# A change to a kernel

A Trainium2 kernel in raw Bass. Each change is traced through the code before it is run; then its result is given, and at the end why.

## The inputs

From the reference program:

~~~python
kernel_name = 'mk_gnn_preln_d2_gnn_r32_39b532'
~~~

The reference program's inputs, by name, type and shape:

~~~text
x: float32 [50000, 256]
src: int32 [25000]
dst: int32 [25000]
edge_attr_10: float32 [25000, 10]
edge_attr_4: float32 [25000, 4]
L0_gnn_w_00_0: float32 [64, 64]
L0_gnn_w_11_0: float32 [64, 64]
L0_gnn_w_01_1: float32 [64, 64]
L0_gnn_w_10_1: float32 [64, 64]
L0_gnn_fc_w1: float32 [10, 64]
L0_gnn_fc_w2: float32 [64, 1]
L1_gnn_W: float32 [8, 256, 32]
L1_gnn_a: float32 [8, 64]
~~~

## The kernel

This version passes the check below. Parts that the changes do not touch are left out, as marked.

~~~python
from contextlib import ExitStack
import numpy as np
import concourse.bass as bass
from concourse import mybir
P = 128
NODES, EDGES, FEAT = 50000, 25000, 256
MUL = 64
HEADS, HID = 8, 32
HIDDEN = 64
TILES = -(-EDGES // P)
EPAD = TILES * P
G = 4
NG = TILES // G
HALF = TILES // 2
GE = G * P
UW = 4 * P
HW = HID + 1
FW = HEADS * HW
# ... lines 19 to 23 left out
LEN_IN = 10
# ... lines 25 to 28 left out
D = 5
DK = 4
R3 = 3
Q = 112
# ... lines 33 to 36 left out
SK = S2 + HEADS
NB = SK // HEADS - 1
BATCH = 3
BATCHES = -(-NG // BATCH)
# ... lines 41 to 46 stand in the diff
COPY_SLOTS = 2
COPIES = NODES // COPY_ROWS
COPY_ROUNDS = COPIES // COPY_SLOTS
assert TILES % G == 0 and COPY_ROWS % COPY_RUN == 0 and COPIES * COPY_ROWS == NODES and 2 * Q * Q == EPAD
W_SCALE = float(1.0 / np.sqrt(2.0 * MUL) * 1.679177 / np.sqrt(64.0) / np.sqrt(16.0))
W_SCALE_11 = float(W_SCALE / np.sqrt(3.0))
RADIAL_SCALE = float(1.0 / np.sqrt(10.0))
# ... lines 54 to 57 left out
I32 = mybir.dt.int32
def wait_past(eng, sem, value):
    if value > 0:
        eng.wait_ge(sem, value)
# ... lines 62 to 74 left out
def tile_cols(u):
    return slice(u * P, (u + 1) * P)
def load_exp_and_ln(nc, act):
    act.add_instruction(mybir.InstLoadActFuncSet(name=nc.get_next_instruction_name(), act_func_set_id=EXP_LN_SET, ins=[], outs=[]))
class Shared:
    pass
def load_lens(eng, sh, lens, done):
# ... lines 82 to 88 stand in the diff
    for k in range(3):
        eng.dma_start(sh.seen[:, k], padded[k:k + EPAD].rearrange("(h q p) -> q h p", h=2, p=P)).then_inc(done, 16)
def load_sources(eng, sh, src, done):
    for h in range(2):
        half = src[h * HALF * P:(h + 1) * HALF * P]
        eng.dma_start(sh.src_seen[:, h], half.rearrange("(q p) -> q p", p=P)).then_inc(done, 16)
def load_ranked(eng, sh, padded, done):
    for k in range(2):
        eng.dma_start(sh.ranked[:, 1, k], padded[1 + k:1 + k + EPAD].rearrange("(h q p) -> q h p", h=2, p=Q)).then_inc(done, 16)
        eng.dma_start(sh.ranked[1:Q, 0, k, 0], padded[1 + k:1 + k + (Q - 1) * Q].rearrange("(q p) -> q p", p=Q)).then_inc(done, 16)
        eng.dma_start(sh.ranked[:, 0, k, 1], padded[1 + k + (Q - 1) * Q:1 + k + (2 * Q - 1) * Q].rearrange("(q p) -> q p", p=Q)).then_inc(done, 16)
def load_group_nodes(eng, sh, padded, done):
    first = padded[1:1 + EPAD].rearrange("(g e) -> g e", e=GE)[:, 0]
    eng.dma_start(sh.group_row[:], first.unsqueeze(0), allow_slow_non_contiguous=True).then_inc(done, 16)
    eng.dma_start(sh.group_node[:], first.unsqueeze(1), allow_slow_non_contiguous=True).then_inc(done, 16)
def order_edges(nc, io, sh):
    PARTS = 4
    PART = EPAD // PARTS
    with ExitStack() as ctx:
        sb = lambda name, shape, dt=F32: ctx.enter_context(nc.sbuf_tensor(f"order_{name}", shape, dt))
        sem = lambda name: ctx.enter_context(nc.semaphore(f"order_{name}"))
# ... lines 110 to 112 left out
        ones = sb("ones", [HALF, 1])
        unsorted = sb("unsorted", [1, 1], I32)
# ... lines 115 to 122 stand in the diff
        rank = sb("rank", [P, 1], I32)
        record = sb("record", [P, RECORD], I32)
        checked = sem("checked")
        counted = sem("counted")
# ... lines 127 to 133 stand in the diff
        ranked = sem("ranked")
        sent = sem("sent")
        table_full = sem("table_full")
        working = sem("working")
        reloaded = sem("reloaded")
# ... lines 139 to 145 left out
        def _(sp):
            load_rows(sp, sh, io.dst, sh.rows_seen)
# ... lines 148 to 163 stand in the diff
                    sp.dma_start(record[:, 0:1], io.src[edges].unsqueeze(1)).then_inc(record_in, 16)
                    sp.dma_start(record[:, 1:2], io.dst[later].unsqueeze(1)).then_inc(record_in, 16)
                    sp.dma_start(record[:, 2:6].bitcast(F32), io.attr_rows[edges]).then_inc(record_in, 16)
                    sp.dma_start(record[:, 6:RECORD].bitcast(F32), io.lens_rows[edges]).then_inc(record_in, 16)
# ... lines 168 to 210 stand in the diff
            pool.iota(sh.place_i[:], [[0, 2], [1, P]], base=0, channel_multiplier=0).then_inc(sh.made, 1)
            pool.memset(sh.w_dst[:], 0.0).then_inc(sh.made, 1)
            pool.iota(sh.edge[:], [[P, TILES]], base=0, channel_multiplier=1).then_inc(sh.made, 1)
            pool.iota(sh.rank_i[:], [[1, Q]], base=1 + int(RANKED), channel_multiplier=0).then_inc(sh.made, 1)
            pool.memset(lower[:], 1.0).then_inc(lower_made, 1)
            pool.wait_ge(lower_made, 2)
            pool.wait_ge(sh.made, 6)
            pool.affine_select(out=lower[:], in_=lower[:], compare_op=ALU.is_gt, fill=0.0, base=0,
                               pattern=[[-1, P]], channel_multiplier=1).then_inc(lower_made, 1)
            pool.affine_select(out=sh.ident[:], in_=sh.ident[:], compare_op=ALU.not_equal, fill=1.0, base=0,
                               pattern=[[-1, P]], channel_multiplier=1).then_inc(sh.made, 1)
            with pool.If(is_unsorted(pool)):
# ... lines 223 to 227 left out
                pool.wait_ge(sent, 16 * TILES)
# ... lines 229 to 237 left out
        def _(dve):
            steps = [0]
            def chain(ins):
# ... lines 241 to 251 stand in the diff
            dve.tensor_reduce(fell[:], falls[:], AX_X, ALU.add).then_inc(checked, 1)
            dve.wait_ge(counted, 1)
            dve.tensor_copy(unsorted[:], sh.psum[0:1, 0, 0:1]).then_inc(flag_set, 1)
            with dve.If(is_unsorted(dve)):
# ... lines 256 to 263 stand in the diff
                    mine = own[:, bass.ds(t, 1)]
                    tile = twice[:, bass.ds(t * P, P)]
                    for c in range(PARTS):
                        dve.tensor_scalar(compared[:], twice[:, c * PART:(c + 1) * PART], mine, 0.0, ALU.is_lt, ALU.add,
                                          accum_out=counts[:, c:c + 1]).then_inc(dve_step, 1)
                        wait_apart(dve, ticks, dve_step, t * STEPS + 3 + c)
                    dve.scalar_tensor_tensor(compared[:, 0:P], tile, mine, lower[:], ALU.is_equal, ALU.mult).then_inc(dve_step, 1)
                    wait_apart(dve, ticks, dve_step, t * STEPS + 3 + PARTS)
                    dve.tensor_reduce(counts[:, PARTS:PARTS + 1], compared[:, 0:P], AX_X, ALU.add).then_inc(dve_step, 1)
                    wait_apart(dve, ticks, dve_step, t * STEPS + 4 + PARTS)
                    dve.tensor_reduce(rank_f[:], counts[:], AX_X, ALU.add).then_inc(dve_step, 1)
                    wait_apart(dve, ticks, dve_step, t * STEPS + 5 + PARTS)
                    dve.tensor_scalar(tile, tile, -1.0, None, ALU.add).then_inc(dve_step, 1)
# ... lines 277 to 283 left out
        sb = lambda part, shape: ctx.enter_context(nc.sbuf_tensor(f"{name}_{part}", shape, F32))
        sem = lambda part: ctx.enter_context(nc.semaphore(f"{name}_{part}"))
# ... lines 286 to 294 left out
        self.rstd = sb("rstd", [P, kept, G])
# ... lines 296 to 303 left out
def statistics(dve, ln, g, rows, mean_read):
    q = g % ln.depth
    for u in range(G):
        last = dve.bn_stats(ln.parts[:, q, u], rows[:, u])
# ... lines 308 to 312 left out
        last = dve.bn_aggr(ln.mean_var[:, q, u], ln.parts[:, q, u])
# ... lines 314 to 319 left out
def guess_inverse_std(act, ln, g, eps):
    q = g % ln.depth
    act.wait_ge(ln.mean_done, g + 1)
    wait_past(act, ln.guess_ready, g)
    act.activation(ln.log_var[:], ln.mean_var[:, q, :, 1], ACT.Ln, bias=eps[:]).then_inc(ln.log_done, 1)
    act.wait_ge(ln.log_done, g + 1)
    wait_past(act, ln.rstd_ready, g - ln.depth + 1)
    act.activation(ln.guess[:, q], ln.log_var[:], ACT.Exp, scale=-0.5).then_inc(ln.guess_ready, 1)
# ... lines 328 to 340 left out
def layers(nc, io, sh):
    with ExitStack() as ctx, ExitStack() as early:
        def tensor(stack, name, shape, dt=F32):
            return stack.enter_context(nc.sbuf_tensor(name, shape, dt))
        sem = lambda name: ctx.enter_context(nc.semaphore(name))
        sems = lambda name, n: [sem(f"{name}{s}") for s in range(n)]
        ps = sh.psum
# ... lines 348 to 354 left out
        norm0 = Norm(ctx, nc, "norm0", D, NG)
        normz = Norm(ctx, nc, "normz", R3, R3)
        radial = tensor(ctx, "radial", [P, G])
# ... lines 358 to 366 left out
        scale = tensor(ctx, "scale", [P, TILES])
        src_next = tensor(ctx, "src_next", [P, TILES])
        from_rows = tensor(ctx, "from_rows", [P, TILES], I32)
        node_next = tensor(ctx, "node_next", [NG, 1])
        node_at = tensor(ctx, "node_at", [NG, 1], I32)
        hidden = tensor(early, "hidden", [P, CHUNKS, GE])
        by_part = tensor(early, "by_part", [P, G, MUL, 3])
# ... lines 374 to 379 stand in the diff
        is_first, is_last, place, work = [spare[:, (6 + 2 * k) * P:(8 + 2 * k) * P].rearrange("p (h e) -> p h e", h=2)
                                          for k in range(4)]
        src_f = tensor(early, "src_f", [HALF, 2, P])
        group_f = tensor(early, "group_f", [1, NG])
# ... lines 384 to 403 left out
        node_rows = tensor(ctx, "node_rows", [P, 1, FEAT])
        node_turned = tensor(ctx, "node_turned", [P, 2, P])
        ends_made = sem("ends_made")
        ends_turned = sem("ends_turned")
# ... lines 408 to 413 stand in the diff
        rows_made = sem("rows_made")
# ... lines 415 to 417 left out
        own_in = sems("own_in", D)
# ... lines 419 to 422 left out
        scaled_step = sem("scaled_step")
# ... lines 424 to 428 left out
        msg_out = sem("msg_out")
# ... lines 430 to 473 left out
        def _(sp):
            def copy(k):
                slot = k % COPY_SLOTS
                wait_past(sp, sh.copied[slot], 16 * (k // COPY_SLOTS))
                some = slice(k * COPY_ROWS, (k + 1) * COPY_ROWS)
# ... lines 479 to 501 left out
            def keep_normed(g):
                sp.wait_ge(normz.relu_done, (g + 1) * G)
                sp.dma_start(by_edge(io.h_rows, NG + g), zh[:, g % 2]).then_inc(zh_kept[g % 2], 16)
# ... lines 505 to 510 left out
            def load_carried(b):
                groups = min(BATCH, NG - b * BATCH)
                if b < 2:
                    sp.wait_ge(msg_done, NG * G)
                else:
# ... lines 516 to 521 stand in the diff
            sp.dma_start(io.src_rows[0:EPAD].rearrange("(h q p) -> q h p", h=2, p=P), src_f[:]).then_inc(rows_stored, 16)
            sp.dma_start(io.src_rows[EPAD:EPAD + NG].unsqueeze(0), group_f[:]).then_inc(rows_stored, 16)
            for g in range(NG + 5):
# ... lines 525 to 530 left out
                    keep_target(g - 2)
# ... lines 532 to 538 stand in the diff
                load_src(j)
            load_src_row(NODE_ROW, io.src_rows[EPAD:EPAD + NG])
# ... lines 541 to 611 left out
        def _(dve):
# ... lines 613 to 617 left out
            def step(ins):
                done[0] += 1
                ins.then_inc(dve_step, 1)
            def columns():
                dve.wait_ge(sh.cols_in, 48)
                dve.tensor_scalar(sh.own_rows[:], sh.own_cols[:], float(NODES - 1), None, ALU.min).then_inc(columns_ready, 1)
                chain(dve.tensor_tensor(same_cols[:], sh.own_cols[:], sh.nxt_cols[:], ALU.is_equal))
# ... lines 625 to 634 stand in the diff
                step(dve.tensor_copy(sh.iota[:], sh.iota_i[:]))
                chain(dve.tensor_copy(seen_f, sh.seen[:]))
                step(dve.tensor_tensor(is_first[:], seen_f[:, 1], seen_f[:, 0], ALU.not_equal))
# ... lines 638 to 641 left out
                for h in range(2):
                    chain(dve.tensor_tensor_scan(ends[:, h, ::-1], work[:, h, ::-1], work[:, h, ::-1], 999.0, ALU.min, ALU.min))
                dve.tensor_scalar(continued[:], is_first[:, :, 0:1], -1.0, 1.0, ALU.mult, ALU.add).then_inc(ends_made, 1)
                dve.wait_ge(ends_made, 1)
                chain(dve.scalar_tensor_tensor(continued[:], ends[:, :, 0:1], 1.0, continued[:], ALU.add, ALU.mult))
# ... lines 647 to 652 stand in the diff
                dve.wait_ge(sh.ranked_in, 96)
                dve.wait_ge(sh.made, 7)
                own, nxt = sh.ranked[:, :, 0], sh.ranked[:, :, 1]
                last, value = prod[0:Q, 1, 0:2, 0:2 * Q], prod[0:Q, 1, 2:4, 0:2 * Q]
# ... lines 657 to 665 left out
            def weights():
                dve.wait_ge(sh.weights_in, 64)
# ... lines 668 to 670 left out
                for c in range(2):
                    for k, out in ((0, sh.w_c[:, c, :, HID]), (1, sh.w_dst[:, c, S2:SK])):
                        chain(dve.tensor_tensor(wprod[:], sh.w_c[:, c, :, 0:HID], sh.a_all[:, :, k * HID:(k + 1) * HID], ALU.mult))
                        chain(dve.tensor_reduce(out, wprod[:], AX_X, ALU.add))
                dve.memset(normz.spare[:], 0.0).then_inc(weights_ready, 1)
# ... lines 676 to 685 stand in the diff
                wait_past(dve, msg_done, (g - 1) * G)
# ... lines 687 to 689 left out
                dve.wait_ge(scaled_step, g * 2 + 2)
                dve.wait_ge(norm0.relu_done, (g + 1) * G)
# ... lines 692 to 721 left out
            def source_stats(g):
                slot = g % D
                dve.wait_ge(rows_in[slot], 16 * G * (g // D + 1))
                statistics(dve, norm0, g, rows[:, slot], norm0.rstd_ready)
                minus_mean(dve, norm0, g)
# ... lines 727 to 793 left out
            def rescale(j):
                dve.wait_ge(total_out, j * G)
                dve.tensor_tensor(carry[:], weighted[:, j % 2, G, :, HID:HW].broadcast_to([P, HEADS, HW]),
                                  total[:, (j - 1) % R3, G - 1], ALU.mult).then_inc(carry_ready, 1)
            def quotients(j):
# ... lines 799 to 803 left out
                dve.tensor_tensor(shared_out[:].rearrange("p g (h d) -> p g h d", h=HEADS), total[:, j % R3, :, :, 0:HID],
                                  inv[:].unsqueeze(3).broadcast_to([P, G, HEADS, HID]), ALU.mult).then_inc(result_step, 1)
                dve.wait_ge(result_step, j * 2 + 2)
                dve.wait_ge(kept_in[slot], 16 * (j // D + 1))
                dve.tensor_tensor(target[slot], target[slot], shared_out[:], ALU.add).then_inc(result_ready, 1)
# ... lines 809 to 818 stand in the diff
                if there(g - 3):
                    target_bias(g - 3)
                if there(g + 2):
                    source_stats(g + 2)
# ... lines 823 to 845 left out
            for j in range(NG + 3):
# ... lines 847 to 858 left out
                if there(j + AHEAD + 1):
                    mark_steps(nth_lookup(j + AHEAD + 1), GE)
        @block.tensor
# ... lines 862 to 885 stand in the diff
                    pe.wait_ge(prod_ready, g + 1)
                wait_past(pe, sum_out, k - 1)
                for c in range(UW // P):
                    last = pe.matmul(ps[:, u % 2, tile_cols(c)], prod[:, g % 2, u, tile_cols(c)],
                                     sel[g % D][:, u], start=(c == 0), stop=True, skip_group_check=True)
                last.then_inc(sum_done, 1)
            def messages(g, u):
                k = g * G + u
                out = ps[:, 4 + u % 2, 0:FEAT]
# ... lines 895 to 904 stand in the diff
                if k:
# ... lines 906 to 908 left out
                    pe.wait_ge(msg_out, k)
                    before = msg[:, g % 2, u - 1] if u else msg[:, (g + 1) % 2, G - 1]
                    at = g % BATCH * GE + u * P
                    last = pe.matmul(out, sh.from_prev[:, b % 2, at:at + P], before, start=False, stop=True, skip_group_check=True)
                last.then_inc(msg_done, 1)
            def turn_target(k):
                pe.wait_ge(normz.relu_done, k + 1)
                wait_past(pe, zturn_out, k - 1)
                for c in range(2):
                    last = pe.transpose(ps[:, 2 + k % 2, tile_cols(c)], zh[:, k // G % 2, k % G, tile_cols(c)], sh.ident[:])
                last.then_inc(zturn_done, 1)
            def score_target(k):
# ... lines 921 to 926 stand in the diff
                                     start=(c == 0), stop=(c == 1))
                last.then_inc(scored, 1)
            def look_up(n, cols, bank, tiles=range(G)):
# ... lines 930 to 933 left out
                for u in tiles:
                    w = min(P, cols - u * P)
                    for h in range(2):
                        last = pe.matmul(ps[0:w, bank, u * (Q + 1):(u + 1) * (Q + 1)], steps[:, n % 2, h, u * P:u * P + w],
                                         delta[:, h], start=(h == 0), stop=(h == 1))
                if (tiles[-1] + 1) * P >= cols:
# ... lines 940 to 956 stand in the diff
            for g in range(NG + 4):
                for u in range(G):
                    k = g * G + u - LAG
                    if there(g):
                        if u < G - 1:
                            sum_runs(g, u + 1)
# ... lines 963 to 970 stand in the diff
                        score_target(k - 3)
# ... lines 972 to 980 left out
            def turn_nodes():
                pe.wait_ge(node_in, 16)
                for c in range(2):
                    last = pe.transpose(ps[:, 5, c * NG:(c + 1) * NG], node_rows[0:NG, 0, tile_cols(c)], sh.ident[0:NG, 0:NG])
                last.then_inc(node_turn_done, 1)
            def score_nodes():
                pe.wait_ge(node_turn_out, 1)
                pe.wait_ge(score_out, NG)
                for c in range(2):
                    last = pe.matmul(ps[0:SK, 7, 0:NG], sh.w_dst[:, c], node_turned[:, c, 0:NG], start=(c == 0), stop=(c == 1))
                last.then_inc(node_scored, 1)
            def turn(j, u):
# ... lines 993 to 995 left out
                for c in range(2):
                    last = pe.transpose(ps[:, u % 2, tile_cols(c)], rows[:, j % D, u, tile_cols(c)], sh.ident[:])
                last.then_inc(turn_done, 1)
            def project(j, u):
# ... lines 1000 to 1002 left out
                for c in range(2):
                    last = pe.matmul(ps[:, 2 + u % 2, 0:FW], turned[:, u % 2, c], sh.w_c[:, c].rearrange("p h d -> p (h d)"),
                                     start=(c == 0), stop=(c == 1))
                last.then_inc(wh_done, 1)
            def place_scores(j):
                pe.wait_ge(run_max_done, j)
                for u in range(G):
                    t = j * G + u
                    last = pe.transpose(ps[0:SK, 6, tile_cols(u)], sh.scores[:, t:t + NB + 1].rearrange("p t h -> p (t h)"), sh.ident[:])
# ... lines 1012 to 1100 left out
            for j in range(NG + 2):
                group(j)
# ... lines 1103 to 1116 stand in the diff
                wait_past(act, msg_done, k - 1)
                act.activation(summed[:, u % 2], ps[:, u % 2], ACT.Copy).then_inc(sum_out, 1)
            def message_out(g, u):
# ... lines 1120 to 1122 left out
                act.activation(msg[:, g % 2, u], ps[:, 4 + u % 2, 0:FEAT], ACT.Copy).then_inc(msg_out, 1)
            def target_relu(k):
# ... lines 1125 to 1129 left out
                act.activation(zh[:, g % 2, u], target[g % D][:, u], ACT.Relu, bias=normz.shift[:, g % R3, u:u + 1],
                               scale=normz.rstd[:, g % R3, u:u + 1]).then_inc(normz.relu_done, 1)
            def target_turned(k):
                wait_past(act, scored, k - R3 + 1)
                act.wait_ge(zturn_done, k + 1)
                act.activation(zturned[:, k % R3], ps[:, 2 + k % 2, 0:FEAT].rearrange("p (c e) -> p c e", c=2),
                               ACT.Copy).then_inc(zturn_out, 1)
            def source_relu(g, u):
                if u == 0:
                    act.wait_ge(norm0.shift_ready, g + 1)
                act.activation(rows[:, g % D, u], rows[:, g % D, u], ACT.Relu,
                               bias=norm0.shift[:, g % D, u:u + 1]).then_inc(norm0.relu_done, 1)
            def load_carried(b):
                groups = min(BATCH, NG - b * BATCH)
# ... lines 1144 to 1164 stand in the diff
            sums_out(0, 0)
            for g in range(NG + 4):
                for u in range(G):
                    k = g * G + u - LAG
                    if there(g):
                        if u < G - 1:
                            sums_out(g, u + 1)
# ... lines 1172 to 1179 stand in the diff
                        target_turned(k - 2)
                    if there(g + 2):
                        source_relu(g + 2, u)
# ... lines 1183 to 1193 left out
            def projected(j, u):
# ... lines 1195 to 1199 left out
                act.activation(wh[:, j % R3, u].rearrange("p h d -> p (h d)"), ps[:, 2 + u % 2, 0:FW], ACT.Copy,
                               scale=scale[:, j * G + u:j * G + u + 1]).then_inc(wh_out, 1)
# ... lines 1202 to 1234 left out
            for u in range(G):
# ... lines 1236 to 1240 left out
                if u == 1:
                    act.wait_ge(node_turn_done, 1)
                    act.activation(node_turned[:, :, 0:NG], ps[:, 5, 0:2 * NG].rearrange("p (c e) -> p c e", c=2), ACT.Copy).then_inc(node_turn_out, 1)
            for j in range(NG + 2):
                group(j)
INPUTS = (("x", (NODES, FEAT), F32), ("src", (EPAD,), I32), ("dst", (EPAD + 2,), I32),
# ... lines 1247 to 1253 stand in the diff
    (io.x, io.src, io.dst, io.src_cols, io.own_cols, io.nxt_cols, io.attr, io.lens, io.attr_rows, io.lens_rows, io.w_a, io.w_b,
     io.fc_w1, io.fc_w2, io.w_c, io.a) = [nc.dram_tensor(name, shape, dt, kind="ExternalInput").ap() for name, shape, dt in INPUTS]
    io.nodes = nc.dram_tensor("nodes", (NODES, FEAT), F32, kind="ExternalOutput").ap()
    work = lambda name, shape, dt=F32: nc.dram_tensor(name, shape, dt, kind="Internal").ap()
    io.h_rows = work("h_rows", (2 * EPAD, FEAT))
    io.keep = work("kept_rows", (NG, P, KEEP))
    io.masks = work("mask_rows", (2, EPAD))
    io.carried = work("carried_rows", (EPAD,))
# ... lines 1262 to 1267 stand in the diff
        sem = lambda name: ctx.enter_context(nc.semaphore(name))
        sh.psum = ctx.enter_context(nc.psum_tensor("psum", [P, 8, 512], F32))
        sh.copied = [sem(f"nodes_copied{s}") for s in range(COPY_SLOTS)]
        sh.rows_seen = sem("rows_seen")
        sh.cols_in = sem("cols_in")
        sh.ranked_in = sem("ranked_in")
# ... lines 1274 to 1279 stand in the diff
        sh.cleared = sem("cleared")
        sh.iota_i = sb("iota_i", [P, P], I32)
        sh.iota = sb("iota", [P, P])
        sh.place_i = sb("place_i", [HALF, 2, P], I32)
        sh.ident = sb("ident", [P, P])
        sh.seen = sb("seen", [HALF, 3, 2, P], I32)
        sh.src_seen = sb("src_seen", [HALF, 2, P], I32)
        sh.group_row = sb("group_row", [1, NG], I32)
        sh.group_node = sb("group_node", [NG, 1], I32)
        sh.edge = sb("edge", [P, TILES], I32)
        sh.rank_i = sb("rank_i", [P, Q], I32)
        sh.src_cols = sb("src_cols_sb", [P, TILES], I32)
        sh.own_cols = sb("own_cols_sb", [P, TILES], I32)
        sh.nxt_cols = sb("nxt_cols_sb", [P, TILES], I32)
        sh.own_rows = sb("own_rows", [P, TILES], I32)
# ... lines 1295 to 1304 stand in the diff
        sh.w_dst = sb("w_dst_sb", [P, 2, SK])
        sh.a_all = sb("a_all", [P, HEADS, 2 * HID])
        sh.from_prev = sb("from_prev", [P, 2, BATCH * GE])
        sh.after = sb("after", [SK, NG])
        sh.eps = sb("eps", [P, 1])
        sh.not_end = sb("not_end", [P, TILES])
        sh.scores = sb("scores", [P, NB + TILES, HEADS])
        sh.ranked = (sh.scores[0:Q, 2 * NB:2 * NB + Q].rearrange("p t h -> p (t h)").bitcast(I32)
                     .rearrange("q (a k h e) -> q a k h e", a=2, k=2, h=2))
        order_edges(nc, io, sh)
        layers(nc, io, sh)
def layout(x, src, dst, edge_attr_10, edge_attr_4, L0_gnn_w_00_0, L0_gnn_w_11_0, L0_gnn_w_01_1, L0_gnn_w_10_1,
           L0_gnn_fc_w1, L0_gnn_fc_w2, L1_gnn_W, L1_gnn_a):
    pad = EPAD - EDGES
    attr_rows = np.concatenate([edge_attr_4, np.zeros((pad, 4), edge_attr_4.dtype)])
    lens_rows = np.concatenate([edge_attr_10, np.zeros((pad, LEN_IN), edge_attr_10.dtype)])
# ... lines 1321 to 1338 stand in the diff
        "x": x,
        "src": src,
        "dst": dst,
# ... lines 1342 to 1363 left out
~~~

## The check

Each version is built for the chip and then run in the instruction-level simulator with its race detector on. The run must end, and the outputs must be finite and agree with the reference within bounds. A version can fail by a data race, a semaphore race, a deadlock, NaN or inf, wrong values, a read of memory that it has not written, or a refusal by the build. The simulator fills memory that was never written with NaN and refuses most reads of bytes that still belong to an earlier tile. The race detector takes semaphore waits and drains, with what follows from them, as order. Queue order serves between TensorE's matmuls and transposes, except in the row-tile case below; on another engine it does not order a compute instruction's write after an earlier compute instruction's read, whatever the distance. It also counts as data races, when nothing orders them, two engines on one PSUM bank and 32-partition quadrant, reads included; two matmuls from different row tiles of one tiling mode into one bank and quadrant; and two Pool instructions in which different Q7 cores both read or both write the same 16 partitions, the cores being counted from each operand's start partition. A wait on an engine's compute instruction covers its earlier compute instructions. Most reads of SBUF or PSUM bytes last written under another tensor's name are refused, padding included.

## Change 1, to the kernel above

~~~diff
--- before.py
+++ after.py
@@ -41,6 +41,9 @@
 KEEP = G * FEAT + GE
 LAG = 3 * G
 CHUNKS = (NG + 1) // 2
+FIRST_CHUNKS = 7
+EARLY_COLS = 2 * GE
+FC_MID = 2 * (CHUNKS - 1)
 LEN_COLS = -(-CHUNKS // 4) * GE
 COPY_ROWS = 500
 COPY_RUN = 5
@@ -82,7 +85,7 @@
     by_group = lens.rearrange("r (g e) -> r g e", e=GE)
     for h in range(2):
         for b in range(4):
-            groups = by_group[:, h * CHUNKS + b:min((h + 1) * CHUNKS, NG):4]
+            groups = by_group[:, 2 * b + h::8]
             into = sh.lens[32 * b + h * LEN_IN:32 * b + (h + 1) * LEN_IN].rearrange("r (k e) -> r k e", e=GE)
             eng.dma_start(into[:, 0:groups.shape[1]], groups).then_inc(done, 16)
 def load_rows(eng, sh, padded, done):
@@ -115,8 +118,7 @@
         part_i = sb("part_i", [P, PART], I32)
         compared = sb("compared", [P, PART])
         twice = sb("twice", [P, EPAD])
-        own_i = sb("own_i", [P, TILES], I32)
-        own = sb("own", [P, TILES])
+        own = sh.not_end
         lower = sb("lower", [P, P])
         counts = sb("counts", [P, PARTS + 1])
         rank_f = sb("rank_f", [P, 1])
@@ -127,7 +129,6 @@
         flag_set = sem("flag_set")
         part_in = sem("part_in")
         part_used = sem("part_used")
-        own_in = sem("own_in")
         lower_made = sem("lower_made")
         record_in = sem("record_in")
         dve_step = sem("dve_step")
@@ -148,16 +149,13 @@
             sp.dma_start(sh.src_cols[:], io.src_cols).then_inc(sh.cols_in, 16)
             sp.dma_start(sh.own_cols[:], io.own_cols).then_inc(sh.cols_in, 16)
             sp.dma_start(sh.nxt_cols[:], io.nxt_cols).then_inc(sh.cols_in, 16)
-            load_group_nodes(sp, sh, io.dst, sh.nodes_seen)
-            load_sources(sp, sh, io.src, sh.nodes_seen)
-            sp.wait_ge(sh.cleared, 5)
-            load_ranked(sp, sh, io.dst, sh.ranked_in)
+            sp.dma_start(io.dst_w, io.dst).then_inc(sh.work_in, 16)
+            sp.dma_start(io.src_w, io.src).then_inc(sh.work_in, 16)
             with sp.If(is_unsorted(sp)):
                 for c in range(PARTS):
                     if c:
                         sp.wait_ge(part_used, c)
                     sp.dma_start(part_i[:], io.dst[1 + c * PART:1 + (c + 1) * PART].partition_broadcast(P)).then_inc(part_in, 16)
-                sp.dma_start(own_i[:], io.own_cols).then_inc(own_in, 16)
                 with sp.Fori(0, TILES) as t:
                     edges = bass.ds(t * P, P)
                     later = bass.ds(t * P + 1, P)
@@ -168,43 +166,42 @@
                     wait_apart(sp, ticks, sent, t * 16 + 16)
                 sp.wait_ge(table_full, 1)
                 whole = io.table.bitcast(F32)
+                sp.wait_ge(sh.work_in, 32)
                 sp.dma_start(io.dst_w[1:1 + EPAD], io.table[:, 1]).then_inc(working, 16)
+                sp.dma_start(io.src_w, io.table[:, 0]).then_inc(working, 16)
                 for c in range(LEN_IN):
                     sp.dma_start(io.lens_w[c], whole[:, 6 + c]).then_inc(working, 16)
-                for at in (0, EPAD + 1):
-                    sp.dma_start(io.dst_w[at:at + 1], io.dst[at:at + 1]).then_inc(working, 16)
-                sp.wait_ge(working, 16 * (3 + LEN_IN))
+                sp.wait_ge(working, 16 * (2 + LEN_IN))
                 sp.wait_ge(sh.rows_seen, 48)
                 sp.wait_ge(sh.cols_in, 48)
-                sp.wait_ge(sh.nodes_seen, 64)
-                sp.wait_ge(sh.ranked_in, 96)
                 sp.wait_ge(sh.attr_in, 16)
-                sp.wait_ge(sh.lens_in, 16)
+                sp.wait_ge(sh.lens_in, 64)
+                sp.wait_ge(sh.lens_more, 64)
                 by_tile = lambda flat: flat.rearrange("(t p) -> p t", p=P)
                 sp.dma_start(sh.src_cols[:], by_tile(io.table[:, 0])).then_inc(reloaded, 16)
                 sp.dma_start(sh.own_cols[:], by_tile(io.dst_w[1:1 + EPAD])).then_inc(reloaded, 16)
                 sp.dma_start(sh.nxt_cols[:], by_tile(io.dst_w[2:2 + EPAD])).then_inc(reloaded, 16)
                 sp.dma_start(sh.attr[:], whole[:, 2:6].rearrange("(t p) c -> p t c", p=P)).then_inc(reloaded, 16)
                 load_rows(sp, sh, io.dst_w, reloaded)
-                load_group_nodes(sp, sh, io.dst_w, reloaded)
-                load_sources(sp, sh, io.table[:, 0], reloaded)
-                load_ranked(sp, sh, io.dst_w, reloaded)
                 load_lens(sp, sh, io.lens_w, reloaded)
-                sp.wait_ge(reloaded, 16 * (4 + 3 + 2 + 2 + 6 + 8))
+                sp.wait_ge(reloaded, 16 * (4 + 3 + 8))
             with sp.Else():
                 sp.sem_inc(ticks)
         @block.scalar
         def _(act):
-            act.dma_start(sh.lens[:], io.lens).then_inc(sh.lens_in, 16)
-            act.dma_start(sh.fc1[:], io.fc_w1).then_inc(sh.fc_in, 16)
-            act.dma_start(sh.fc2[:], io.fc_w2).then_inc(sh.fc_in, 16)
+            act.wait_ge(sh.rows_seen, 48)
+            act.wait_ge(sh.cleared, 1)
+            for cols, landed in ((slice(0, EARLY_COLS), sh.lens_in), (slice(EARLY_COLS, LEN_COLS), sh.lens_more)):
+                for b in range(4):
+                    some = slice(32 * b, 32 * b + 2 * LEN_IN)
+                    act.dma_start(sh.lens[some, cols], io.lens[some, cols]).then_inc(landed, 16)
+                if cols.start == 0:
+                    act.dma_start(sh.fc1[:], io.fc_w1).then_inc(sh.fc_in, 16)
+                    act.dma_start(sh.fc2[:], io.fc_w2).then_inc(sh.fc_in, 16)
             act.dma_start(sh.attr[:], io.attr).then_inc(sh.attr_in, 16)
-            act.dma_start(sh.w_a[:], io.w_a).then_inc(sh.weights_in, 16)
-            act.dma_start(sh.w_b[:], io.w_b).then_inc(sh.weights_in, 16)
-            act.dma_start(sh.w_c[:], io.w_c).then_inc(sh.weights_in, 16)
-            act.dma_start(sh.a_all[:], io.a).then_inc(sh.weights_in, 16)
         @block.gpsimd
         def _(pool):
+            pool.memset(sh.from_prev[:], 0.0).then_inc(sh.from_cleared, 1)
             pool.memset(ones[:], 1.0).then_inc(lower_made, 1)
             pool.memset(sh.ident[:], 0.0).then_inc(sh.made, 1)
             pool.iota(sh.iota_i[:], [[1, P]], base=0, channel_multiplier=0).then_inc(sh.made, 1)
@@ -241,11 +238,11 @@
                 steps[0] += 1
                 ins.then_inc(dve_step, 1)
                 dve.wait_ge(dve_step, steps[0])
+            dve.memset(sh.lens[:], 0.0).then_inc(sh.cleared, 1)
             dve.memset(sh.ranked[:, 0, :, 0], 0).then_inc(sh.cleared, 1)
             dve.memset(sh.eps[:], EPS).then_inc(sh.cleared, 1)
             dve.memset(sh.after[:], -BIG).then_inc(sh.cleared, 1)
             dve.memset(sh.scores[:, 0:NB], 0.0).then_inc(sh.cleared, 1)
-            dve.memset(sh.from_prev[:], 0.0).then_inc(sh.cleared, 1)
             dve.wait_ge(sh.rows_seen, 48)
             chain(dve.tensor_copy(seen_f[:], sh.seen[:, 0:2]))
             chain(dve.tensor_tensor(falls[:].rearrange("q (h p) -> q h p", h=2), seen_f[:, 1], seen_f[:, 0], ALU.is_lt))
@@ -256,8 +253,8 @@
                 for c in range(PARTS):
                     dve.wait_ge(part_in, 16 * (c + 1))
                     dve.tensor_scalar(twice[:, c * PART:(c + 1) * PART], part_i[:], 2.0, None, ALU.mult).then_inc(part_used, 1)
-                dve.wait_ge(own_in, 16)
-                dve.tensor_scalar(own[:], own_i[:], 2.0, None, ALU.mult).then_inc(part_used, 1)
+                dve.wait_ge(sh.cols_in, 48)
+                dve.tensor_scalar(own[:], sh.own_cols[:], 2.0, None, ALU.mult).then_inc(part_used, 1)
                 dve.wait_ge(part_used, PARTS + 1)
                 dve.wait_ge(lower_made, 3)
                 with dve.Fori(0, TILES) as t:
@@ -374,6 +371,7 @@
         prod = tensor(early, "prod", [P, 2, G, UW])
         summed = tensor(early, "summed", [P, 2, UW])
         zh = tensor(early, "zh", [P, 2, G, FEAT])
+        factor_row = zh[0:2 * CHUNKS, 1].rearrange("p u f -> p (u f)")[:, GE:2 * GE]
         zturned = tensor(early, "zturned", [P, R3, 2, P])
         spare = prod[0:HALF, 0].rearrange("p u c -> p (u c)")
         seen_f = spare[:, 0:6 * P].rearrange("p (k h e) -> p k h e", k=3, h=2)
@@ -408,6 +406,8 @@
         hidden_in = sem("hidden_in")
         hidden_done = sem("hidden_done")
         factor_in = sem("factor_in")
+        factor_row_out = sem("factor_row_out")
+        factor_turned = sem("factor_turned")
         factor_out = sem("factor_out")
         dve_step = sem("dve_step")
         columns_ready = sem("columns_ready")
@@ -516,6 +516,15 @@
                     sp.wait_ge(total_done, (b - 1) * BATCH * G)
                 sp.dma_start(sh.from_prev[P - 1:P, b % 2, 0:groups * GE],
                              io.carried[b * BATCH * GE:(b * BATCH + groups) * GE].unsqueeze(0)).then_inc(carried_in[b % 2], 16)
+            sp.dma_start(sh.w_a[:], io.w_a).then_inc(sh.weights_in, 16)
+            sp.dma_start(sh.w_b[:], io.w_b).then_inc(sh.weights_in, 16)
+            sp.dma_start(sh.w_c[:], io.w_c).then_inc(sh.weights_in, 16)
+            sp.dma_start(sh.a_all[:], io.a).then_inc(sh.weights_in, 16)
+            sp.wait_ge(sh.work_in, 32)
+            load_sources(sp, sh, io.src_w, sh.nodes_seen)
+            load_group_nodes(sp, sh, io.dst_w, sh.nodes_seen)
+            sp.wait_ge(sh.cleared, 5)
+            load_ranked(sp, sh, io.dst_w, sh.ranked_in)
             sp.wait_ge(rows_made, 1)
             sp.dma_start(io.carried.rearrange("(h q p) -> q h p", h=2, p=P), carried[:]).then_inc(rows_stored, 16)
             sp.dma_start(io.masks.rearrange("k (h q p) -> q k h p", h=2, p=P), masks[:]).then_inc(rows_stored, 16)
@@ -532,7 +541,7 @@
                 if there(g - 5):
                     keep_normed(g - 5)
                 if g == CHUNKS:
-                    sp.wait_ge(factor_out, CHUNKS)
+                    sp.wait_ge(factor_out, 2)
                     for j in range(3):
                         load_src(j)
             for j in range(3, AHEAD):
@@ -625,10 +634,6 @@
                 dve.scalar_tensor_tensor(sh.end_rows[:], same_cols[:], SKIP, sh.own_cols[:], ALU.mult, ALU.add).then_inc(columns_ready, 1)
                 step(dve.tensor_scalar(sh.not_end[:], same_cols[:], -BIG, None, ALU.mult))
                 step(dve.tensor_scalar(src_next[:], sh.src_cols[:], 1.0, None, ALU.add))
-                dve.wait_ge(sh.nodes_seen, 64)
-                step(dve.tensor_copy(src_f[:], sh.src_seen[:]))
-                step(dve.tensor_copy(group_f[:], sh.group_row[:]))
-                step(dve.tensor_scalar(node_next[:], sh.group_node[:], 1.0, None, ALU.add))
             def row_marks():
                 dve.wait_ge(sh.made, 7)
                 step(dve.tensor_copy(place[:], sh.place_i[:]))
@@ -647,6 +652,10 @@
                 chain(dve.tensor_scalar(continued[:], continued[:], -1.0, None, ALU.add))
                 step(dve.tensor_tensor(carried[:], place[:], continued[:].broadcast_to([HALF, 2, P]), ALU.is_equal))
                 step(dve.tensor_scalar(masks[:, 0], is_first[:], -BIG, None, ALU.mult))
+                dve.wait_ge(sh.nodes_seen, 64)
+                step(dve.tensor_copy(src_f[:], sh.src_seen[:]))
+                step(dve.tensor_copy(group_f[:], sh.group_row[:]))
+                step(dve.tensor_scalar(node_next[:], sh.group_node[:], 1.0, None, ALU.add))
                 chain(dve.tensor_scalar(masks[:, 1], is_last[:], -BIG, None, ALU.mult))
                 dve.memset(normz.spare[:], 0.0).then_inc(rows_made, 1)
             def ranks():
@@ -676,10 +685,10 @@
             def products(g):
                 slot, q = g % D, g % 2
                 inverse_std(dve, norm0, g)
-                dve.wait_ge(factor_out, g % CHUNKS + 1)
+                dve.wait_ge(factor_out, 1 if g < 2 * FIRST_CHUNKS else 2)
                 wait_past(dve, prod_ready, g)
                 dve.wait_ge(norm0.rstd_ready, g + 1)
-                dve.tensor_tensor(radial[:], sh.factors[:, g // CHUNKS, g % CHUNKS], norm0.rstd[:, g], ALU.mult).then_inc(scaled_step, 1)
+                dve.tensor_tensor(radial[:], sh.factors[:, :, g], norm0.rstd[:, g], ALU.mult).then_inc(scaled_step, 1)
                 dve.wait_ge(scaled_step, g * 2 + 1)
                 dve.tensor_tensor(scaled[:], sh.attr[:, g * G:(g + 1) * G],
                                   radial[:].unsqueeze(2).broadcast_to([P, G, 4]), ALU.mult).then_inc(scaled_step, 1)
@@ -809,10 +818,10 @@
             columns()
             row_marks()
             source_stats(0)
-            source_stats(1)
             weights()
             dve.wait_ge(ends_turned, 1)
             chain(dve.tensor_copy(sh.end_cols[:], ps[:, 6, 0:TILES]))
+            source_stats(1)
             for g in range(NG + 6):
                 if there(g - 6):
                     scores_out(g - 6)
@@ -862,24 +871,23 @@
         def _(pe):
             def hidden_chunk(c):
                 b, k = c % 4, c // 4
-                both = c + CHUNKS < NG
-                some = slice(32 * b, 32 * b + (2 if both else 1) * LEN_IN)
-                n = (2 if both else 1) * HIDDEN
+                if k * GE == EARLY_COLS and b == 0:
+                    pe.wait_ge(sh.lens_more, 64)
                 wait_past(pe, hidden_done, c - 3)
-                pe.matmul(ps[0:n, c % 4], sh.fc1[some, 0:n], sh.lens[some, k * GE:(k + 1) * GE],
-                          start=True, stop=True).then_inc(hidden_in, 1)
-            def factors(c):
-                both = c + CHUNKS < NG
-                n = (2 if both else 1) * HIDDEN
-                h = 2 if both else 1
+                pe.matmul(ps[:, c % 4], sh.fc1[:, b], sh.lens[:, k * GE:(k + 1) * GE], start=True, stop=True).then_inc(hidden_in, 1)
+            def factor_rows(c):
                 pe.wait_ge(hidden_done, c + 1)
-                wait_past(pe, factor_out, c)
-                if c >= 2:
-                    pe.wait_ge(msg_out, (c - 2) * G + 2)
+                last = pe.matmul(ps[0:2 * CHUNKS, 7], sh.fc2[:, FC_MID - 2 * c:FC_MID - 2 * c + 2 * CHUNKS], hidden[:, c],
+                                 start=(c in (0, FIRST_CHUNKS)), stop=(c in (FIRST_CHUNKS - 1, CHUNKS - 1)))
+                if c in (FIRST_CHUNKS - 1, CHUNKS - 1):
+                    last.then_inc(factor_in, 1)
+            def turn_factors(k):
+                pe.wait_ge(factor_row_out, k + 1)
+                pe.wait_ge(sh.made, 7)
                 for u in range(G):
-                    at = FEAT + 2 * u
-                    last = pe.matmul(ps[:, 5, at:at + h], hidden[0:n, c, tile_cols(u)], sh.fc2[0:n, 0:h], start=True, stop=True)
-                last.then_inc(factor_in, 1)
+                    last = pe.transpose(ps[:, 7, u * 2 * CHUNKS:(u + 1) * 2 * CHUNKS], factor_row[:, tile_cols(u)],
+                                        sh.ident[0:2 * CHUNKS, 0:2 * CHUNKS])
+                last.then_inc(factor_turned, 1)
             def sum_runs(g, u):
                 k = g * G + u
                 if u == 0:
@@ -895,10 +903,6 @@
                 vec = out[:, MUL:FEAT].rearrange("p (o m) -> p m o", m=3)
                 pe.wait_ge(sum_out, k + 1)
                 wait_past(pe, msg_out, k - 1)
-                if k == 1:
-                    pe.wait_ge(factor_out, 2)
-                if u == 3:
-                    pe.wait_ge(factor_out, min(g + 3, CHUNKS))
                 pe.matmul(out[:, 0:MUL], summed[:, u % 2, tile_cols(0)], sh.w_a[:], start=True, stop=False, skip_group_check=True)
                 for m in range(3):
                     last = pe.matmul(vec[:, m], summed[:, u % 2, tile_cols(1 + m)], sh.w_b[:], start=False, stop=(k == 0), skip_group_check=True)
@@ -921,6 +925,7 @@
                 g, u = k // G, k % G
                 pe.wait_ge(zturn_out, k + 1)
                 if u == 0:
+                    pe.wait_ge(factor_out, 2)
                     wait_past(pe, score_out, g - 1)
                 for c in range(2):
                     last = pe.matmul(ps[:, 6 + g % 2, u * HEADS:(u + 1) * HEADS], zturned[:, k % R3, c], sh.w_dst[:, c, S2:SK],
@@ -940,17 +945,19 @@
                     last.then_inc(looked_up, 1)
             pe.wait_ge(sh.fc_in, 32)
             pe.wait_ge(sh.cleared, 5)
-            pe.wait_ge(sh.lens_in, 16)
+            pe.wait_ge(sh.lens_in, 64)
             for c in range(CHUNKS):
                 hidden_chunk(c)
-                if c == 9:
+                if c > 0 and c - 1 < FIRST_CHUNKS:
+                    factor_rows(c - 1)
+                if c == FIRST_CHUNKS + 3:
+                    turn_factors(0)
+                if c == 16:
                     pe.wait_ge(sh.made, 7)
                     pe.wait_ge(ends_made, 1)
                     for h in range(2):
                         last = pe.transpose(ps[:, 6, h * HALF:(h + 1) * HALF], ends[:, h], sh.ident[0:HALF, 0:HALF])
                     last.then_inc(ends_turned, 1)
-                if c in (12, 13):
-                    factors(c - 12)
             pe.wait_ge(weights_ready, 1)
             pe.wait_ge(hidden_done, CHUNKS)
             sum_runs(0, 0)
@@ -963,8 +970,13 @@
                         elif there(g + 1):
                             sum_runs(g + 1, 0)
                         messages(g, u)
-                    if u == 2 and g + 2 < CHUNKS:
-                        factors(g + 2)
+                    for c in (FIRST_CHUNKS + 2 * (g * G + u), FIRST_CHUNKS + 2 * (g * G + u) + 1):
+                        if c < CHUNKS:
+                            if c == FIRST_CHUNKS:
+                                pe.wait_ge(factor_out, 1)
+                            factor_rows(c)
+                    if g * G + u == 11:
+                        turn_factors(1)
                     if 0 <= k - 1 < TILES:
                         turn_target(k - 1)
                     if 0 <= k - 3 < TILES:
@@ -1103,14 +1115,17 @@
         @block.scalar
         def _(act):
             def silu(c):
-                n = (2 if c + CHUNKS < NG else 1) * HIDDEN
                 act.wait_ge(hidden_in, c + 1)
-                act.activation(hidden[0:n, c], ps[0:n, c % 4], ACT.Silu, scale=RADIAL_SCALE).then_inc(hidden_done, 1)
-            def factors_out(c):
-                h = 2 if c + CHUNKS < NG else 1
-                act.wait_ge(factor_in, c + 1)
-                act.activation(sh.factors[:, 0:h, c].rearrange("p h u -> p u h"),
-                               ps[:, 5, FEAT:FEAT + 2 * G].rearrange("p (u h) -> p u h", h=2)[:, :, 0:h], ACT.Copy).then_inc(factor_out, 1)
+                act.activation(hidden[:, c], ps[:, c % 4], ACT.Silu, scale=RADIAL_SCALE).then_inc(hidden_done, 1)
+            def factor_rows_out(k):
+                act.wait_ge(factor_in, k + 1)
+                wait_past(act, factor_turned, k)
+                act.activation(factor_row, ps[0:2 * CHUNKS, 7], ACT.Copy).then_inc(factor_row_out, 1)
+            def factors_out(k):
+                some = slice(0, 2 * FIRST_CHUNKS) if k == 0 else slice(2 * FIRST_CHUNKS, 2 * CHUNKS)
+                act.wait_ge(factor_turned, k + 1)
+                act.activation(sh.factors[:, :, some], ps[:, 7, 0:G * 2 * CHUNKS].rearrange("p (u g) -> p u g", u=G)[:, :, some],
+                               ACT.Copy).then_inc(factor_out, 1)
             def sums_out(g, u):
                 k = g * G + u
                 act.wait_ge(sum_done, k + 1)
@@ -1144,21 +1159,18 @@
                 wait_past(act, msg_done, (b - 1) * BATCH * G)
                 act.dma_start(sh.from_prev[P - 1:P, b % 2, 0:groups * GE],
                               io.carried[b * BATCH * GE:(b * BATCH + groups) * GE].unsqueeze(0)).then_inc(carried_in[b % 2], 16)
-            for c in range(14):
+            for c in range(CHUNKS):
                 silu(c)
-                if c >= 12:
-                    factors_out(c - 12)
+                if c == FIRST_CHUNKS + 2:
+                    factor_rows_out(0)
+                if c == FIRST_CHUNKS + 6:
+                    factors_out(0)
             load_exp_and_ln(nc, act)
             act.wait_ge(sh.cleared, 5)
-            for u in range(G):
-                source_relu(0, u)
-            guess_inverse_std(act, norm0, 0, sh.eps)
-            for c in range(14, CHUNKS):
-                silu(c)
-            load_exp_and_ln(nc, act)
-            for u in range(G):
-                source_relu(1, u)
-            guess_inverse_std(act, norm0, 1, sh.eps)
+            for g in range(2):
+                for u in range(G):
+                    source_relu(g, u)
+                guess_inverse_std(act, norm0, g, sh.eps)
             act.wait_ge(rows_stored, 64)
             for b in range(2):
                 load_carried(b)
@@ -1172,8 +1184,10 @@
                         elif there(g + 1):
                             sums_out(g + 1, 0)
                         message_out(g, u)
-                    if u == 2 and g + 2 < CHUNKS:
-                        factors_out(g + 2)
+                    if g * G + u == 10:
+                        factor_rows_out(1)
+                    if g * G + u == 12:
+                        factors_out(1)
                     if 0 <= k < TILES:
                         target_relu(k)
                     if 0 <= k - 2 < TILES:
@@ -1247,7 +1261,7 @@
           ("src_cols", (P, TILES), I32), ("own_cols", (P, TILES), I32), ("nxt_cols", (P, TILES), I32),
           ("attr", (P, TILES, 4), F32),
           ("lens", (P, LEN_COLS), F32), ("attr_rows", (EPAD, 4), F32), ("lens_rows", (EPAD, LEN_IN), F32), ("w_a", (P, MUL), F32), ("w_b", (P, MUL), F32),
-          ("fc_w1", (P, 2 * HIDDEN), F32), ("fc_w2", (P, 2), F32), ("w_c", (P, 2, HEADS, HW), F32),
+          ("fc_w1", (P, 4, 2 * HIDDEN), F32), ("fc_w2", (P, FC_MID + 2 * CHUNKS), F32), ("w_c", (P, 2, HEADS, HW), F32),
           ("a", (P, HEADS, 2 * HID), F32))
 def build(nc):
     io, sh = Shared(), Shared()
@@ -1262,6 +1276,7 @@
     io.src_rows = work("src_rows", (EPAD + NG,))
     io.table = work("edge_table", (EPAD, RECORD), I32)
     io.dst_w = work("dst_work", (EPAD + 2,), I32)
+    io.src_w = work("src_work", (EPAD,), I32)
     io.lens_w = work("lens_work", (LEN_IN, EPAD))
     with ExitStack() as ctx:
         sb = lambda name, shape, dt=F32: ctx.enter_context(nc.sbuf_tensor(name, shape, dt))
@@ -1274,6 +1289,9 @@
         sh.nodes_seen = sem("nodes_seen")
         sh.attr_in = sem("attr_in")
         sh.lens_in = sem("lens_in")
+        sh.lens_more = sem("lens_more")
+        sh.work_in = sem("work_in")
+        sh.from_cleared = sem("from_cleared")
         sh.fc_in = sem("fc_in")
         sh.weights_in = sem("weights_in")
         sh.made = sem("made")
@@ -1295,10 +1313,10 @@
         sh.end_rows = sb("end_rows", [P, TILES], I32)
         sh.end_cols = sb("end_cols", [P, TILES])
         sh.attr = sb("attr_sb", [P, TILES, 4])
-        sh.factors = sb("factors", [P, 2, CHUNKS, G])
+        sh.factors = sb("factors", [P, G, 2 * CHUNKS])
         sh.lens = sb("lens_sb", [P, LEN_COLS])
-        sh.fc1 = sb("fc1", [P, 2 * HIDDEN])
-        sh.fc2 = sb("fc2", [P, 2])
+        sh.fc1 = sb("fc1", [P, 4, 2 * HIDDEN])
+        sh.fc2 = sb("fc2", [P, FC_MID + 2 * CHUNKS])
         sh.w_a = sb("w_a_sb", [P, MUL])
         sh.w_b = sb("w_b_sb", [P, MUL])
         sh.w_c = sb("w_c_sb", [P, 2, HEADS, HW])
@@ -1321,18 +1339,18 @@
     src = np.concatenate([src, np.zeros(pad, src.dtype)])
     dst = np.concatenate([np.full(1, -1, dst.dtype), dst, np.full(pad, PAD_NODE, dst.dtype), np.full(1, PAD_NODE + 1, dst.dtype)])
     lens = np.zeros((P, LEN_COLS), lens_rows.dtype)
-    fc_w1 = np.zeros((P, 2 * HIDDEN), L0_gnn_fc_w1.dtype)
-    fc_w2 = np.zeros((P, 2), L0_gnn_fc_w2.dtype)
+    fc_w1 = np.zeros((P, 4, 2 * HIDDEN), L0_gnn_fc_w1.dtype)
+    fc_w2 = np.zeros((P, FC_MID + 2 * CHUNKS), L0_gnn_fc_w2.dtype)
     for c in range(CHUNKS):
         for h in range(2):
-            g = h * CHUNKS + c
+            g = 2 * c + h
             if g < NG:
                 at = 32 * (c % 4) + h * LEN_IN
                 lens[at:at + LEN_IN, c // 4 * GE:(c // 4 + 1) * GE] = lens_rows[g * GE:(g + 1) * GE].T
     for h in range(2):
         for b in range(4):
-            fc_w1[32 * b + h * LEN_IN:32 * b + (h + 1) * LEN_IN, h * HIDDEN:(h + 1) * HIDDEN] = L0_gnn_fc_w1
-        fc_w2[h * HIDDEN:(h + 1) * HIDDEN, h:h + 1] = L0_gnn_fc_w2
+            fc_w1[32 * b + h * LEN_IN:32 * b + (h + 1) * LEN_IN, b, h * HIDDEN:(h + 1) * HIDDEN] = L0_gnn_fc_w1
+        fc_w2[h * HIDDEN:(h + 1) * HIDDEN, FC_MID + h:FC_MID + h + 1] = L0_gnn_fc_w2
     w_c = np.zeros((P, 2, HEADS, HW), L1_gnn_W.dtype)
     w_c[:, :, :, 0:HID] = L1_gnn_W.transpose(1, 0, 2).reshape(2, P, HEADS, HID).transpose(1, 0, 2, 3)
     return {
~~~

### Trace

1. Hunks in order.
 - New constants; with TILES=196, NG=49, CHUNKS=25: EARLY_COLS=1024, FC_MID=48, LEN_COLS=3584.
 - `load_lens` strides groups by 8.
 - `own` becomes a view of `sh.not_end`; `own_i` and `own_in` go.
 - SP copies dst and src to `dst_w` and `src_w` (`work_in`); ranked, source and node loads leave the first block; `reloaded` is recounted.
 - ACT splits the lens loads (`lens_in`, `lens_more`); weight loads move to SP in `layers`.
 - Pool clears `from_prev` (`from_cleared`); DVE clears `sh.lens`.
 - `factor_row` is a view of `zh`; factors go through PSUM bank 7 with `factor_in`, `factor_row_out`, `factor_turned`, `factor_out`.
 - DVE moves `src_f`, `group_f`, `node_next` and `source_stats(1)`.
 - ACT runs all 25 `silu` first. Layout and tensor shapes of fc1, fc2 and factors change.

2. Lens layout. Layout puts group 2c+h at rows 32(c%4)+10h, column block c//4. Reload uses `2 * b + h::8`, so its entry k is group 8k+2b+h = 2(4k+b)+h. For b=0, h=0 the groups are 0..48, seven blocks; for b=0, h=1 they are 1..41, six. Both agree with the layout.

3. Are all 128 rows of `sh.lens` written before the full-height matmul? The DMA fills rows 32b..32b+19 only. `dve.memset(sh.lens[:], 0.0)` writes the rest and is the first `cleared` increment; ACT waits `cleared` 1 before its DMAs, and PE waits `cleared` 5 and `lens_in` 64 (four DMAs). Chunk 7 has k=1 and reads columns 512..1023. Chunk 8 has k=2, b=0, exactly where `pe.wait_ge(sh.lens_more, 64)` stands. `fc1[:, b]` is zero off its own rows, so the other blocks' finite data contribute nothing. `cleared` still has five increments: lens, ranked, eps, after, scores.

4. `from_cleared` is incremented and never waited on. Does the Pool memset of `from_prev` race the DMA into row P-1? It is Pool's first instruction, and `made` reaches 7 only at Pool's later affine_select on `ident`. The count is ident, iota_i, place_i, w_dst, edge, rank_i, then the select: seven. A wait on an engine's compute instruction covers its earlier compute instructions. DVE waits `made` 7 in `row_marks`, then increments `rows_made`; SP waits that before the stores that raise `rows_stored` to 64; ACT waits 64 before `load_carried`. The chain is complete, and PE's read comes behind that DMA.

5. Work copies. In the sorted case, `sp.wait_ge(sh.work_in, 32)` precedes `load_sources(..., io.src_w, ...)`. In the unsorted case SP waits `work_in` 32, then overwrites `dst_w[1:]` and `src_w`, then waits 16*(2+10)=192, matching 12 DMAs. `dst_w[0]` and the last element keep the copied ends. `reloaded` is 4+3+8=15 DMAs, as counted. The first fills of lens are awaited by `lens_in` 64 and `lens_more` 64. ACT's issue of these depends only on `rows_seen` and `cleared`, so no circle forms.

6. `own` on `sh.not_end`: it is written after `cols_in` 48 and read in the loop with a `wait_apart` behind each reader, before `columns()` rewrites it. `sh.own_cols` is reloaded only after `table_full`, which needs ranks made from `own`. Closed.

7. Factor rows. `fc2` holds weights at columns 48+h. The slice [48-2c, 98-2c) puts them at row 2c+h; c=24 gives [0,50), inside the 98 columns. The output is ps[0:50,7], one bank. The first round is c=0..6 with start at 0 and stop at 6; the second is 7..24. Start clears bits for bank 7 in quadrants 0 and 1, and nothing else printed writes bank 7 between a round's start and its stop: hidden uses 0 to 3, the sums 0 and 1, ends 6, messages 4 and 5. The rounds accumulate correctly.

8. Startup interleave. PE c=7 issues factor_rows(6), needing `hidden_done` 7. ACT after silu(9) waits `factor_in` 1. PE c=10 needs `hidden_done` 7, then `factor_row_out` 1. ACT after silu(13) waits `factor_turned` 1, already issuable. PE c=16 waits `ends_made`; DVE reaches that with no need of ACT. DVE then waits `nodes_seen` 64 (two source and two node DMAs, which SP issues before it waits on `rows_made`), `weights_in` 64 (also SP's) and `ends_turned`. ACT's relus for group 1 wait `source_stats(1)`, after `ends_turned`; by then ACT has finished every silu, so PE is free. No cycle.

9. Main loop, n=g*4+u. n=0 runs c=7 and 8 after `factor_out` 1, so bank 7 has been read. n=4 runs c=15 and 16. n=8 runs 23 and 24, and raises `factor_in` to 2. ACT at n=10 waits that. PE n=11 waits `factor_row_out` 2, issued by ACT after message_out 10, for which PE messages 10 already exist. ACT n=12 waits `factor_turned` 2. DVE products(0..13) need only `factor_out` 1; products(14) needs 2, set around g=3. The 14 groups match seven chunks of two.

10. Transpose and copy shapes. `factor_row[:, tile_cols(u)]` is [50,128], identity 50x50, output [128,50] at columns 50u: 200 in all. ACT copies [P,4,14], then [P,4,36], into disjoint columns of `sh.factors`. `sh.factors[:, :, g]` is [P,4] against `rstd[:, g]` [P,4]. All operands are legal: the PE writes PSUM and ACT reads it.

11. Does `factor_row` collide with `zh`? It is slot 1, u=2,3. The first relu there is k=6 at n=18; ACT itself waited `factor_turned` 2 at n=12. The second row copy waits `factor_turned` 1. Views made in lines 384 to 403 are not shown, so any other alias of `zh` remains unseen.

12. Bank 7 again: score_target(4) writes it at n=19. `pe.wait_ge(factor_out, 2)` stands at u==0 from score_target(0), n=15, after ACT's n=12. Thus ACT's read never meets a PE write. The removed bank 5 waits served only the old factor columns there. Hidden banks 0 to 3 are free after `hidden_done` 25.

13. Moved DVE steps: `src_f` and `group_f` now come before the `rows_made` memset, which is what SP's stores wait on. `load_ranked` has six DMAs, 96, after `cleared` 5. The added persistent space is about 1.9 KiB, and the order phase loses two tensors; the total cannot be formed.

14. Weighing: no fault is found. The riskiest new access is bank 7's reuse between factor rounds and scores, closed by `pe.wait_ge(factor_out, 1)` and `pe.wait_ge(factor_out, 2)`. The unwaited `from_cleared` is covered by `made` 7. The forecast is a pass, with the hidden aliases and the space total as remaining doubt.

Verdict before the run: it passes the check (chance of passing: 83 in 100).

### Result

The version failed with a data race.

~~~text
RaceCondition: Single-core race (core 0)
READ(attr_sb) without proper synchronization with prior op WRITE(attr_sb) that updates attr_in to 16, but this READ only waited on attr_in >= 0. The prior op is SDMA packets on HWDGE queue of Activation (qActDynamicHW) engines 0,1,2,3,4,5,6,7,8,9,10,11,12,13,14,15 (#10 on engine 0).
Prior Instruction I-156 : ACT DMACopy out=[dt.float32@attr_sb_set:[[784, 128], [1, 784]]] in=[dt.float32@attr_set:[[784, 128], [1, 784]]] queue=qActDynamicHW mode=Copy oob_is_err=True cce_op=AluOpType.bypass single_packet=False ant_dge_precooked=True  update:S[attr_in]+=16
Current Instruction I-3703 : DVE TensorTensor wait:S[scaled_step]>=1 out=[dt.float32@scaled_set:[[16, 128], [1, 16]]] in=[dt.float32@attr_sb_set:[[784, 128], [1, 16]], dt.float32@radial_set:[[4, 128], [1, 4], [0, 4]]] op=AluOpType.mult  update:S[scaled_step]++1
~~~

## Trying a fix

The message says that DVE instruction I-3703, the multiply of `sh.attr` by `radial` in `products`, reads `attr_sb` with `attr_in` waited to 0 only, while ACT's DMA I-156 raises it by 16. No printed DVE line waits on `attr_in`; SP's wait lies in the unsorted branch. Before the change ACT issued the four weight loads behind `attr` on its own queue, so DVE's `dve.wait_ge(sh.weights_in, 64)` likely covered `attr` too: an engine's completion increment lands after its earlier writes. Moving those loads to SP removed that cover. DVE needs a wait of its own before the first `products`. One wait in `weights()` serves all groups and leaves the loads where the change put them. The moved or split lens, fc, source, node and ranked loads have printed waits.

~~~diff
--- before.py
+++ after.py
@@ -675,4 +675,5 @@
             def weights():
                 dve.wait_ge(sh.weights_in, 64)
+                dve.wait_ge(sh.attr_in, 16)
                 step(dve.tensor_scalar(sh.w_a[0:MUL], sh.w_a[0:MUL], W_SCALE, None, ALU.mult))
                 step(dve.tensor_scalar(sh.w_a[MUL:P], sh.w_a[MUL:P], W_SCALE_11, None, ALU.mult))
~~~

`weights()` runs before every `products`, so the full count of 16 orders the `attr` load ahead of each DVE read. ACT issues that DMA after `rows_seen` 48 and `cleared` 1, neither of which needs `weights()`, so no circle forms. The unsorted reload leaves `attr_in` at 16. No space is added. The remaining risk is a later fault that this stop hid, such as an alias of `zh` or bank 7 in left-out lines; a pass is more likely. Chance of passing: 82 in 100.

The patched version passed the check.

The run confirms that one DVE wait on `attr_in` is enough for this check; the patched version was not run on a chip. It cures the fault and gives up no part of the change, only some overlap: the weight products, the `sh.end_cols` copy, `source_stats(1)` and what follows on DVE before the first multiply that reads `sh.attr`, such as `source_stats(2)` and `ranks()`, now wait for `attr` as well. The latest place to mend is in `products`, before the multiply that reads `sh.attr`. The unsorted reload was not tested alone.

## Why change 1 failed

The DMA page of the Trainium skill gives the rule: only the full completion count shows that the data landed. The old cover held because these 128-partition copies use all 16 engines, and each engine's increment for a weight load lands after that engine's earlier writes, its share of `attr` among them. A chip does not put `attr` ahead of the moved weight loads either, since engines round-robin between the SP and ACT rows, so stale `attr` is possible.

The trace in hindsight. Step 5 checked the reload counts and the first fills of lens, but never asked who waits for the first fill of `sh.attr`. Step 8 noted that `weights_in` 64 is "also SP's" and used it only to rule out a cycle, not to ask what else that wait had covered. Searching the printed code of the failing version for `attr_in` gives, besides its creation, the increment on ACT and one wait, inside `sp.If(is_unsorted(sp))`. Step 14's "no fault is found" is therefore false. The recounted numbers of steps 2, 4, 5 and 9 hold: 7 and 6 lens blocks, `made` 7, 12 and 15 DMAs, and chunks 7 to 24 spread over n=0 to 8. They concern other accesses, and the patched version leaves those lines unchanged.

To carry over. When DMAs are moved from one queue to another, look at each load that stays ahead of them and find its own completion wait before its first reader; a wait on the moved loads may have been the only thing covering it.
